# A change to a kernel

A Trainium2 kernel in raw Bass. Each change is traced through the code before it is run; then its result is given, and at the end why.

## The inputs

The reference program's inputs, by name, type and shape:

~~~text
L0_attn_x: float32 [8, 256, 128]
L0_attn_in_w: float32 [256, 128]
L0_attn_in_b: float32 [256]
L0_attn_conv_w: float32 [256, 1, 4]
L0_attn_conv_b: float32 [256]
L0_attn_xp_w: float32 [32, 256]
L0_attn_xp_b: float32 [32]
L0_attn_out_w: float32 [128, 16]
L0_attn_out_b: float32 [128]
L0_ffn_w1_w: float32 [512, 128]
L0_ffn_w1_s: float32 [512]
L0_ffn_w2_w: float32 [512, 128]
L0_ffn_w2_s: float32 [512]
L0_ffn_h1_w: float32 [512, 512]
L0_ffn_h1_s: float32 [512]
L0_ffn_h2_w: float32 [512, 512]
L0_ffn_h2_s: float32 [512]
L0_ffn_w3_w: float32 [128, 512]
L0_ffn_w3_s: float32 [128]
L1_attn_wq: float32 [128, 1024]
L1_attn_wk: float32 [128, 1024]
L1_attn_wv: float32 [128, 1024]
L1_attn_wo: float32 [1024, 128]
L1_attn_W1: float32 [16, 64, 64]
L1_attn_b1: float32 [16, 1, 64]
L1_attn_theta: float32 [16, 64, 1]
L1_attn_theta_bias: float32 [16, 1, 1]
L1_attn_alpha: float32 [64]
L1_attn_gamma: float32 [16, 1, 64]
L1_attn_beta: float32 [16, 1, 64]
L1_ffn_gate_w: float32 [8, 128]
L1_ffn_gate_b: float32 [8]
L1_ffn_w1: float32 [8, 128, 512]
L1_ffn_b1: float32 [8, 512]
L1_ffn_w2: float32 [8, 512, 128]
L1_ffn_b2: float32 [8, 128]
L1_ffn_sw1: float32 [128, 512]
L1_ffn_sb1: float32 [512]
L1_ffn_sw2: float32 [512, 128]
L1_ffn_sb2: float32 [128]
~~~

## The kernel

This version passes the check below. Parts that the changes do not touch are left out, as marked.

~~~python
# ... lines 1 to 3 stand in the diff
F32 = mybir.dt.float32
F32R = mybir.dt.float32r
U32 = mybir.dt.uint32
ALU = mybir.AluOpType
ACT = mybir.ActivationFunctionType
AX_X = mybir.AxisListType.X
P = 128
BATCH, SEQ, D = 8, 256, 128
TOK = BATCH * SEQ
NB = 512
NBLK = TOK // NB
# ... lines 15 to 17 left out
DI, NST, TAPS = 256, 16, 4
DC = DI // P
PAD = TAPS - 1
NH, HD, CH = 16, 64, 64
NCH = SEQ // CH
NQ = NH // 2
QD = NQ * HD
EXP = 8
NE = EXP + 1
# ... lines 27 to 39 stand in the diff
M_CENTER, M_MEAN, M_NEG, M_IDENT = range(4)
class Signal:
    def __init__(self, sem, per):
        self.sem, self.per = sem, per
# ... lines 44 to 47 left out
def build(nc, a, out):
    with ExitStack() as ctx:
        def sb(name, shape, dt=F32):
            return ctx.enter_context(nc.sbuf_tensor(name, shape, dt))
        def sem(name):
            return ctx.enter_context(nc.semaphore(name))
# ... lines 54 to 62 left out
        def mat(n):
            return mats[:, n * P:(n + 1) * P]
        def col(name, k=0, n=1, rows=P):
            return cols[0:rows, COLS[name][0] + k:COLS[name][0] + k + n]
# ... lines 67 to 71 left out
        wq = sb("wq", [P, 2, NH * HD], F32R)
        wk = sb("wk", [P, 2, NH * HD], F32R)
        wt = sb("wt", [P, 2, NH * HD], F32R)
        sw1 = sb("sw1", [P, HID])
        xb_s = sb("xb_s", [P, 2, NB], F32R)
# ... lines 77 to 89 stand in the diff
        w_th, gate_w = gw[:, 0:NH], gw[:, NH:NH + EXP]
        wqo = sb("wqo", [P, D])
        w_init = sb("w_init", [P, QD])
        e_init = sb("e_init", [P, NH * HD])
        gg = sb("gg", [P, NH * HD])
        gb = got[:, 0].rearrange("p k d -> p (k d)")
        xb_t = sb("xb_t", [P, 2, NB], F32R)
# ... lines 97 to 129 left out
        xp_w = xg[:, 1].rearrange("p t d -> p (t d)")[:, 0:DC * 96].rearrange("p (k n) -> p k n", k=DC)
        xp_b = small[0:96, 378:379]
        out_w = xgT[0:NST, 1, P:P + D]
        pstat = small[:, 0:16]
        dev = small[:, 64:80]
        be_wo = small[:, 381:382]
        eps_ln = small[:, 379:381]
# ... lines 137 to 143 stand in the diff
        idf = scratch[:, 896:928].rearrange("p (j e) -> p j e", e=2)
        tsum = scratch[:, 928:944].rearrange("p (j e) -> p j e", e=1)
# ... lines 146 to 148 left out
        table = acc[:, 0:QUADS * 4 * KC * EXP]
        all_ones, lower = acc[:, 0:P], acc[:, P:2 * P]
        ahead, full = acc[:, 1280:1408], acc[:, 1408:1536]
        rows, steps, ends, tiles, bases = (acc[:, 1536 + n:1536 + n + w] for n, w in (
            (0, 4 * QUADS), (64, NT), (80, EXP), (88, EXP), (96, EXP)))
# ... lines 154 to 160 stand in the diff
        WBUF = 5
        def shared(i):
            return got[:, i // 2].rearrange("p k d -> p (k d)")[:, i % 2 * NB:(i % 2 + 1) * NB]
        def wbuf(k):
            n = k % WBUF
            return wtile[:, n] if n < 3 else got[:, n - 1].rearrange("p (a k) d -> p a (k d)", a=2)
# ... lines 167 to 174 stand in the diff
        PREP = 18
        CLOADS = 15 * 16
# ... lines 177 to 204 left out
        x_st = [sem("x_st" + str(i)) for i in range(NBLK)]
        x_ld = sem("x_ld")
        b_cld = signal("b_cld", 16)
# ... lines 208 to 215 stand in the diff
        z_ve = signal("z_ve", 2 * NCH)
        z_r = signal("z_r", 2 * NCH)
# ... lines 218 to 231 left out
        s_out, s_in, s_add = sem("s_out"), sem("s_in"), sem("s_add")
# ... lines 233 to 268 left out
        slot_no = {k: n for n, (k, _, _) in enumerate(slots)}
        last_slot = {n % 7: (s, v) for n, (_, s, v) in enumerate(slots)}
        def slot_bank(*key):
            return bank(2) if key == ("norm", 1, NBLK - 1) else bank(slot_no[key] % 7)
        RING0 = 4
        ring = []
        def ring_pair(kind, i, c, who):
            ring.extend(((kind, i, (c, p)), who) for p in range(2))
        def ring_each(kind, i, who):
            ring.extend(((kind, i, q), who) for q in range(NQ))
# ... lines 279 to 289 stand in the diff
        def ring_tiles(steps):
            for k in steps:
                if k == 0:
                    ring.append((("qt", 0, 0), r_act))
                if k >= 2:
                    ring.append((("y", k - 2, 0), r_act))
                if (k + 1) % 4 == 0 and k + 1 < TILES:
# ... lines 297 to 348 left out
        taken_no = {}
# ... lines 350 to 371 left out
        def _(sp):
# ... lines 373 to 401 left out
            sp.dma_start(wkT, a["wkT"]).then_inc(ld_c, 16)
            sp.dma_start(sw2[:, :, :], a["mw2"][:, EXP * KC:, :]).then_inc(ld_m, 16)
# ... lines 404 to 410 stand in the diff
            sp.wait_ge(b_ctc, 1)
            sp.dma_start(comb_dram, combT_all).then_inc(c_st, 16)
            sp.wait_ge(c_st, 16)
            def comb_of(i):
                if i:
                    sp.wait_ge(t_out.sem, t_out.at(i - 1, 1))
                sp.dma_start(combT[:, :].rearrange("e (j t) -> e j t", t=P),
                             comb_by_e[:, i * NCH:(i + 1) * NCH, :]).then_inc(b_cld.sem, 16)
# ... lines 419 to 424 stand in the diff
                if k >= WBUF:
                    sp.wait_ge(r_pe, ring_no["y", k - WBUF, 0] + 1)
                e = sp.value_load(tile_e[0:1, k:k + 1], min_val=0, max_val=EXP - 1)
                sp.dma_start(wbuf(k)[:, 0], a["mw1"][:, bass.ds(e, 1), :]).then_inc(w_ld[k % WBUF], 16)
                sp.dma_start(wbuf(k)[:, 1].rearrange("p (k d) -> p k d", d=D),
                             a["mw2"].rearrange("p (e k) d -> p e k d", k=KC)[:, bass.ds(e, 1)])\
                    .then_inc(w_ld[k % WBUF], 16)
# ... lines 432 to 437 left out
            sp.wait_ge(x_sc, 2 * NT * 16)
            slots_in(0)
            for k in range(WBUF):
                weights_in(k)
            slots_in(1)
            for k in range(TILES):
                n = k // 4
                if k + WBUF < TILES:
# ... lines 446 to 458 stand in the diff
                elif i + 1 < NBLK:
                    sp.wait_ge(f_add, i)
                else:
                    sp.wait_ge(t_res.sem, t_res.at(i, 1))
                sp.dma_start(out[:, i * NB:(i + 1) * NB], acc[:, i * NB:(i + 1) * NB]).then_inc(t_dma, 16)
            sp.wait_ge(t_dma, NBLK * 16)
        @block.gpsimd
        def _(pool):
# ... lines 467 to 470 left out
            pool.memset(zeros, 0.0).then_inc(zeroed, 1)
# ... lines 472 to 484 left out
            def step(ins):
                done[0] += 1
                ins.then_inc(p_pool, 1)
# ... lines 488 to 500 left out
            def split_tokens(i):
                pool.tensor_copy(xb_s[:, 0], xn[:, i * NB:(i + 1) * NB]).then_inc(b_xs.sem, 1)
                pool.wait_ge(b_xs.sem, b_xs.at(i, 1))
                pool.tensor_tensor(xb_s[:, 1], xn[:, i * NB:(i + 1) * NB], xb_s[:, 0],
                                   ALU.subtract).then_inc(b_xs.sem, 1)
                pool.tensor_scalar(xb_t[:, 0], xn[:, i * NB:(i + 1) * NB], 1.0, None, ALU.add).then_inc(b_xs.sem, 1)
                pool.wait_ge(b_xs.sem, b_xs.at(i, 3))
                pool.tensor_scalar(x_less[:, :], xb_t[:, 0], 1.0, None, ALU.subtract).then_inc(b_xs.sem, 1)
                pool.wait_ge(b_xs.sem, b_xs.at(i, 4))
                pool.tensor_tensor(xb_t[:, 1], xn[:, i * NB:(i + 1) * NB], x_less[:, :],
                                   ALU.subtract).then_inc(b_xs.sem, 1)
            def query_deviations(i, c):
                for p in range(2):
# ... lines 514 to 546 stand in the diff
            split_tokens(0)
            spreads(1, 2)
            spreads(1, 3)
            for i in range(NBLK):
                for c in range(NCH):
# ... lines 552 to 558 left out
                    pool.tensor_tensor(small[:, 64:80], small[:, 16:32],
                                       eta_all[:, (i * NCH + c) * NH:(i * NCH + c + 1) * NH], ALU.mult).then_inc(z_ce, 1)
# ... lines 561 to 572 left out
        def _(pe):
            def open_slot(*key):
                n = slot_no[key]
                if n >= 7:
                    _, s, v = slots[n - 7]
                    pe.wait_ge(s, v)
                return slot_bank(*key)
            def centre(turn, i):
# ... lines 581 to 589 left out
                pe.matmul(bank(7), mat(M_CENTER), x_sb[:, blk(i)], start=True, stop=True).then_inc(ln_centred, 1)
            def squares_mean(turn, i):
# ... lines 592 to 597 left out
                for j in range(NB // P):
                    mm = pe.matmul(to[:, j:j + 1], lsq[:, j * P:(j + 1) * P], mats[:, M_MEAN * P:M_MEAN * P + 1],
                                   start=True, stop=True)
                mm.then_inc(ln_var, 1)
            def spread_over(turn, i):
                pe.wait_ge(ln_dg, norm_no[turn, i] + 1)
                pe.matmul(slot_bank("norm", turn, i), mat(M_MEAN), lsq, start=True, stop=True).then_inc(ln_bc, 1)
            def gates(to, a, z):
                for j in range(a, z):
                    mm = pe.matmul(to[:, (j - a) * (NH + EXP):(j - a + 1) * (NH + EXP)], xn[:, j * P:(j + 1) * P],
                                   gw[:, :], start=True, stop=True)
                mm.then_inc(b_gate, 1)
            def state_inputs(i):
                pe.wait_ge(a_hs.sem, a_hs.at(i, DC))
                to = open_slot("xp", i, 0)[0:96]
                for k in range(DC):
                    mm = pe.matmul(to, xp_w[:, k], hs[:, k], start=(k == 0), stop=(k == DC - 1))
                mm.then_inc(a_xp.sem, 1)
            def folded_weights():
# ... lines 617 to 622 left out
                for q in range(NQ):
                    mm = pe.matmul(to[:, 2 * P:2 * P + NH].rearrange("p (h q) -> p q h", h=2)[:, q],
                                   wkT[:, q], col("theta", 2 * q, 2), start=True, stop=True)
                mm.then_inc(p_pe, 1)
# ... lines 627 to 636 left out
            for i in range(NBLK):
# ... lines 638 to 652 left out
                for k in range(KC):
                    pe.wait_ge(a_u.sem, a_u.at(i, k + 1))
                    for m in range(KC):
                        mm = pe.matmul(to[m], h1[:, k, m * P:(m + 1) * P], u0[:, k],
# ... lines 657 to 663 left out
                for k in range(KC):
                    pe.wait_ge(a_g1.sem, a_g1.at(i, k + 1))
                    for m in range(KC):
                        mm = pe.matmul(to[m], h2[:, k, m * P:(m + 1) * P], g1[:, k],
                                       start=(k == 0), stop=(k == KC - 1), skip_group_check=True)
                        if k == KC - 1:
                            mm.then_inc(a_h2.sem, 1)
# ... lines 671 to 681 left out
                for k in range(KC):
                    pe.wait_ge(a_g2.sem, a_g2.at(i, k + 1))
                    mm = pe.matmul(to, w3[:, k], g2[:, k], start=(k == 0), stop=(k == KC - 1))
                mm.then_inc(a_w3.sem, 1)
# ... lines 686 to 697 left out
            def free(kind, i, which):
                n = ring_no[kind, i, which]
                if n >= 3:
                    k, who = ring[n - 3]
                    pe.wait_ge(who, taken_no[k])
# ... lines 703 to 705 left out
            def product(to, left, right):
                for n, (l, r) in enumerate(((0, 0), (1, 0), (0, 1))):
                    mm = pe.matmul(to, left(l), right(r), start=(n == 0), stop=(n == 2))
                return mm
# ... lines 710 to 724 left out
            def turn(kind, i, c, pair):
                for s in range(2):
                    to = free(kind, i, (c, s))
                    for n in range(4):
                        mm = pe.transpose(to[:, n * P:(n + 1) * P], pair(4 * s + n), mat(M_IDENT))
                    mm.then_inc(r_pe, 1)
# ... lines 731 to 740 left out
            def shared_down(i):
                if i:
                    pe.wait_ge(s_in, i)
                pe.wait_ge(r_act, taken_no["su", i, KC - 1])
                pe.wait_ge(ld_m, 16)
                pe.matmul(bank(7), wqo[:, :], xn[:, i * NB:(i + 1) * NB], start=True, stop=False, skip_group_check=True)
                for f in range(KC):
                    mm = pe.matmul(bank(7), sw2[:, f], hid[:, f], start=False, stop=(f == KC - 1),
                                   skip_group_check=True)
                mm.then_inc(s_out, 1)
            def slots_turned(n):
# ... lines 752 to 758 stand in the diff
                pe.wait_ge(r_act, taken_no["qt", n, 0])
                pe.wait_ge(w_ld[k % WBUF], 32 * (k // WBUF + 1))
                to = free("mu", k, 0)
                for f in range(KC):
                    mm = pe.matmul(to[:, f * P:(f + 1) * P], wbuf(k)[:, 0, f * P:(f + 1) * P],
                                   xgT[:, n % 2, t * P:(t + 1) * P], start=True, stop=True)
                mm.then_inc(r_pe, 1)
            def tile_down(k):
                pe.wait_ge(r_act, taken_no["mu", k, 0])
                to = free("y", k, 0)
                for f in range(KC):
                    mm = pe.matmul(to[:, 0:P], hidt[:, k % 2, f], wbuf(k)[:, 1, f * P:(f + 1) * P],
                                   start=(f == 0), stop=(f == KC - 1))
                mm.then_inc(r_pe, 1)
# ... lines 773 to 783 left out
            def through(to, x, w, i, c, done, first):
                if not first:
                    pe.wait_ge(r_dve, taken_no["w", i, (c if done is q_pe else c - 1, 1)])
                pe.wait_ge(z_bias, 4 * (biased[0] + biased[2]))
                for p in range(2):
                    for q in range(NQ):
                        for b in range(BPB):
# ... lines 791 to 793 left out
                            mm = pe.matmul(ps[64 * b:64 * b + 64, at:at + HD], x[r, q, fr:fr + CH],
                                           w(r, b, q), start=False, stop=True, skip_group_check=True)
                    mm.then_inc(done.sem, 1)
# ... lines 797 to 811 left out
            def keys_through(i, c):
                if c:
                    through(0, xkT, lambda r, b, q: wst[r, b, q * HD:(q + 1) * HD], i, c, z_pe, False)
                else:
                    pe.wait_ge(r_act, taken_no["k", i, NQ - 1])
# ... lines 817 to 823 left out
            def queries_through(i, c):
                if c == 0:
                    pe.wait_ge(r_act, taken_no["q", i, NQ - 1])
                through(2, xqT, lambda r, b, q: wst[r, b, q * HD:(q + 1) * HD], i, c, q_pe, False)
            def updates(i, c):
                pe.wait_ge(r_act, taken_no["kt", i, (c, 1)])
                to = [free("w", i, (c, b)) for b in range(BPB)]
                pe.wait_ge(z_eg.sem, z_eg.at(i, 2 * c + 2))
                for b in range(BPB):
                    for q in range(NQ):
                        for p in range(2):
# ... lines 835 to 837 left out
                            mm = pe.matmul(to[b][64 * p:64 * p + 64, q * HD:(q + 1) * HD],
                                           ktok[r, nat], eg[r, par], start=True, stop=True,
                                           skip_group_check=True)
                    mm.then_inc(r_pe, 1)
# ... lines 842 to 848 left out
            def project_rest(i, a, z):
                pe.wait_ge(r_act, taken_no["v", i, (z - 1, 1)])
                for q in range(NQ):
                    mm = pe.matmul(bank(7)[:, a * P:z * P], wo[:, q], xqT[:, q, a * P:z * P], start=False,
                                   stop=(q == NQ - 1),
                                   skip_group_check=True)
# ... lines 855 to 861 stand in the diff
                return mm
            def routed_out(b):
# ... lines 864 to 868 left out
            def tokens_turned(g):
                to = free("x", 0, g)
                for n in range(4):
                    mm = pe.transpose(to[:, n * P:(n + 1) * P], xn[:, (4 * g + n) * P:(4 * g + n + 1) * P],
                                      mat(M_IDENT))
                mm.then_inc(r_pe, 1)
# ... lines 875 to 880 left out
            def shares_turned():
                pe.wait_ge(b_comb, 1)
                pe.transpose(bank(3)[:, 3 * P:4 * P], comb_all, mat(M_IDENT)).then_inc(b_ct, 1)
# ... lines 884 to 983 left out
        def _(act):
# ... lines 985 to 1001 left out
            for i in range(NBLK):
# ... lines 1003 to 1009 left out
                for m in range(KC):
# ... lines 1011 to 1013 left out
                    act.activation(u0[:, m], slot_bank("w1", i, m), ACT.Silu,
                                   scale=col("w1_s", m)).then_inc(a_silu.sem, 1)
                squared(*ahead_of[0])
                for m in range(KC):
                    act.wait_ge(a_h1.sem, a_h1.at(i, m + 1))
                    act.activation(g1[:, m], slot_bank("h1", i, m), ACT.Gelu,
                                   scale=col("h1_s", m)).then_inc(a_g1.sem, 1)
                spread_in(*ahead_of[0])
                for m in range(DC):
                    act.wait_ge(a_conv.sem, a_conv.at(i, m + 1))
                    act.activation(hs[:, m], conv[:, m], ACT.Silu, bias=col("conv_b", m)).then_inc(a_hs.sem, 1)
# ... lines 1025 to 1029 left out
                act.activation(ssm[0:NST, 1], xp[32:32 + NST], ACT.Identity, bias=xp_b[32:32 + NST]).then_inc(a_ex.sem, 1)
                act.activation(ssm[0:NST, 0], xp[0:NST], ACT.Exp, bias=xp_b[0:NST]).then_inc(a_ex.sem, 1)
                act.activation(ssm[0:NST, 2], xp[64:64 + NST], ACT.Copy).then_inc(a_ex.sem, 1)
                act.wait_ge(a_ex.sem, a_ex.at(i, 1))
                act.activation(ssm[0:NST, 3], ssm[0:NST, 1], ACT.Tanh, scale=0.5).then_inc(a_ex.sem, 1)
                act.wait_ge(a_ex.sem, a_ex.at(i, 2))
                act.activation(ssm[0:NST, 0], ssm[0:NST, 0], ACT.Exp, scale=-1.0).then_inc(a_ex.sem, 1)
# ... lines 1037 to 1040 left out
                for m in range(KC):
                    act.wait_ge(a_h2.sem, a_h2.at(i, m + 1))
                    act.activation(g2[:, m], slot_bank("h2", i, m), ACT.Gelu,
                                   scale=col("h2_s", m)).then_inc(a_g2.sem, 1)
                if len(ahead_of) == 2:
                    spread_in(*ahead_of[1])
                if i == 2:
                    for p in range(2):
                        act.wait_ge(p_pe, p + 2)
                        act.activation(wt[:, 0, p * QD:(p + 1) * QD], slot_bank("wt", 0, p), ACT.Copy).then_inc(w_hi, 1)
            act.wait_ge(p_dve, PREP)
            def take(kind, i, which):
                act.wait_ge(r_pe, ring_no[kind, i, which] + 1)
                return bank(ring_bank((kind, i, which)))
            def keys_in(i, a=0, z=NQ):
                for q in range(a, z):
# ... lines 1057 to 1059 left out
                    act.activation(xkT[:, q], src, ACT.Copy).then_inc(r_act, 1)
            def queries_in(i):
                for q in range(NQ):
                    src = take("q", i, q)
                    act.wait_ge(t_out.sem, t_out.before(i, 1))
                    act.activation(xqT[:, q], src, ACT.Copy).then_inc(r_act, 1)
            def keys_by_token(i, c):
                for p in range(2):
# ... lines 1068 to 1070 left out
                    act.activation(ktok[:, p * QD:(p + 1) * QD], src, ACT.Copy).then_inc(r_act, 1)
            def queries_turned(i, c):
                for s in range(2):
                    act.activation(xqT[:, 4 * s:4 * s + 4, c * P:(c + 1) * P],
                                   take("v", i, (c, s)).rearrange("p (q t) -> p q t", q=4),
                                   ACT.Copy).then_inc(r_act, 1)
            def key_squares(i, c):
                for p in range(2):
                    act.wait_ge(z_pe.sem, z_pe.at(i, 2 * c + p + 1))
                    act.wait_ge(z_eg.sem, z_eg.at(i, 2 * c) if c else z_eg.before(i, 2 * NCH))
                    act.activation(squares(p), qd(bank(p)), ACT.Square, scale=0.125).then_inc(z_sq.sem, 1)
# ... lines 1082 to 1086 left out
            def shared_in(i):
                act.wait_ge(s_out, i + 1)
                act.activation(shared(i), bank(7), ACT.Copy).then_inc(s_in, 1)
            def shared_gelus(i, a=0, z=KC):
                if i and a == 0:
                    act.wait_ge(s_out, i)
                for f in range(a, z):
                    act.activation(hid[:, f], take("su", i, f), ACT.Gelu,
                                   bias=col("b1", EXP * KC + f)).then_inc(r_act, 1)
            def slots_back(n):
# ... lines 1097 to 1099 left out
                act.activation(xgT[:, n % 2], src, ACT.Copy).then_inc(r_act, 1)
            def tile_gelus(k):
# ... lines 1102 to 1106 left out
                for f in range(KC):
                    ins = act.activation(hidt[:, k % 2, f], src[:, f * P:(f + 1) * P], ACT.Gelu,
                                         bias=b1t[:, k * KC + f:k * KC + f + 1])
# ... lines 1110 to 1118 stand in the diff
                        slots_back(0)
                    if k >= 2:
                        tile_back(k - 2)
                    if (k + 1) % 4 == 0 and k + 1 < TILES:
# ... lines 1123 to 1134 stand in the diff
                    if i == 0 and c < 2:
                        for j in range(2):
                            act.wait_ge(x_st[2 * c + j], 16)
                    if c >= 2:
                        act.wait_ge(z_eg.sem, z_eg.at(i, 2 * c - 2))
                    else:
# ... lines 1141 to 1147 stand in the diff
            squared(1, NBLK - 1)
            keys_in(0, 3, NQ)
# ... lines 1150 to 1156 left out
            for i in range(NBLK):
# ... lines 1158 to 1170 left out
                if i == 0:
                    act.wait_ge(b_ct, 1)
                    act.activation(combT_all, bank(3)[:, 3 * P:4 * P], ACT.Copy).then_inc(b_ctc, 1)
# ... lines 1174 to 1176 left out
                    queries_turned(i - 1, 3)
                tiles(steps_of(i, 1, 0, 1))
# ... lines 1179 to 1184 stand in the diff
                    shared_in(2)
                tiles(steps_of(i, 1, 1, 9))
# ... lines 1187 to 1193 left out
                query_squares(i, 1)
                tiles(steps_of(i, 2, 1, 4))
# ... lines 1196 to 1203 stand in the diff
                tiles(steps_of(i, 3, 0, 1))
# ... lines 1205 to 1214 stand in the diff
                    targets_in(i + 1, 0)
                    key_squares(i + 1, 0)
# ... lines 1217 to 1221 left out
        def _(dve):
            tt, ts, stt = dve.tensor_tensor, dve.tensor_scalar, dve.scalar_tensor_tensor
# ... lines 1224 to 1226 left out
            def diagonals(turn, i):
                dve.wait_ge(ln_rs, norm_no[turn, i] + 1)
                for j in range(NB // P):
                    ins = ts(lsq[:, j * P:(j + 1) * P], mat(M_IDENT), dev[:, j:j + 1], float(P), ALU.mult, ALU.mult)
                ins.then_inc(ln_dg, 1)
            def normalised(turn, i):
                dve.wait_ge(ln_rb, norm_no[turn, i] + 1)
                o = xn[:, blk(i)]
                if turn:
                    tt(by_chunk(o), by_batch(bank(7)), by_batch(lsq), ALU.mult).then_inc(ln_out.sem, 1)
                else:
                    tt(o, bank(7), lsq, ALU.mult).then_inc(ln_out.sem, 1)
            done = [0]
            def step(ins):
                done[0] += 1
                ins.then_inc(p_dve, 1)
# ... lines 1243 to 1251 left out
            def scaled_weights():
                for q in range(NQ):
                    ins = ts(wo[:, q], wo[:, q], col("gamma", q), None, ALU.mult)
# ... lines 1255 to 1281 left out
            def best_two(n, a, z):
# ... lines 1283 to 1285 left out
                for j in range(a, z):
                    ins = dve.max(top[:, 8 * j:8 * j + 8], score[:, 8 * j:8 * j + 8])
                link(ins)
                for j in range(a, z):
                    ins = dve.max_index(at_idx[:, j], top[:, 8 * j:8 * j + 8], score[:, 8 * j:8 * j + 8])
                link(ins)
            n_steps = [0]
            def link(ins):
                n_steps[0] += 1
                ins.then_inc(b_step, 1)
                dve.wait_ge(b_step, n_steps[0])
# ... lines 1297 to 1301 left out
            for i in range(NBLK):
# ... lines 1303 to 1307 left out
                for m in range(DC):
# ... lines 1309 to 1312 left out
                    for t in range(1, TAPS):
                        dve.wait_ge(a_step, i * (DC * (TAPS - 1)) + (m * (TAPS - 1) + t))
                        ins = stt(o, hpad[:, m, :, t:t + SEQ], col("conv_w", m * TAPS + t), o, ALU.mult, ALU.add)
# ... lines 1316 to 1367 left out
            def take(kind, i, which):
                dve.wait_ge(r_pe, ring_no[kind, i, which] + 1)
                return bank(ring_bank((kind, i, which)))
# ... lines 1371 to 1393 left out
            def finish(i):
# ... lines 1395 to 1397 left out
                for b in range(BPB):
                    ins = stt(o[:, b], by_chunk(bank(7))[:, b], be_wo[:, 0:1], o[:, b], ALU.add, ALU.add)
# ... lines 1400 to 1416 left out
            def gradients(i, c, past):
                half = (slice(0, QD), slice(QD, 2 * QD))
                eight = (slice(0, 8), slice(8, 16))
                def normal(p):
                    dve.wait_ge(z_r.sem, z_r.at(i, 2 * c + p + 1))
                    tt(qd(xh[:, half[p]]), qd(bank(p)), over_d(rr[:, eight[p]]), ALU.mult).then_inc(z_xh.sem, 1)
# ... lines 1423 to 1425 left out
                def shifted(p):
                    dve.wait_ge(r_act, taken_no["t", i, (c, p)])
# ... lines 1428 to 1441 left out
                def stepped(p):
                    tt(qd(eg[:, half[p]]), qd(gx[:, half[p]]), over_d(ce[:, eight[p]]), ALU.mult).then_inc(z_eg.sem, 1)
                def totalled(p):
# ... lines 1445 to 1448 left out
                    if p == 0:
                        tt(esum[:, ev], past_sum[:, ev], eg[:, ev], ALU.add).then_inc(z_es.sem, 1)
                    else:
                        tt(half_of(esum, 0), half_of(past_sum, 0), half_of(eg, 1), ALU.add)
                        tt(half_of(esum, 1), half_of(past_sum, 1), half_of(eg, 0), ALU.add).then_inc(z_es.sem, 1)
# ... lines 1454 to 1495 left out
            t3 = top.rearrange("p (j e) -> p j e", e=EXP)
# ... lines 1497 to 1501 left out
            for n, hot in ((0, first), (1, second)):
                ins = tt(hot, nos.unsqueeze(1).to_broadcast([P, NT, EXP]),
                         idf[:, :, n:n + 1].to_broadcast([P, NT, EXP]), ALU.is_equal)
            link(ins)
            link(tt(mask.rearrange("p (e j) -> p j e", e=EXP), first, second, ALU.add))
            link(dve.tensor_tensor_scan(within, ahead, mask, 0.0, ALU.mult, ALU.add))
            tt(ahead, within, mask, ALU.subtract).then_inc(b_mask, 1)
# ... lines 1509 to 1514 stand in the diff
                return t.unsqueeze(2).to_broadcast([P, EXP, n])
            dve.wait_ge(b_rank, 1)
            link(tt(by_expert(full), per_expert(bank(2)[:, P:P + EXP], NT),
                    steps.unsqueeze(1).to_broadcast([P, EXP, NT]), ALU.is_gt))
            link(dve.tensor_reduce(tiles, by_expert(full), AX_X, ALU.add))
            link(dve.tensor_tensor_scan(ends, all_ones[:, 0:EXP], tiles, 0.0, ALU.mult, ALU.add))
            link(tt(bases, ends, tiles, ALU.subtract))
            link(stt(by_expert(slot), per_expert(bases, NT), float(P), by_expert(bank(2)[:, 0:P]), ALU.mult, ALU.add))
            slot_of = slot.rearrange("p (e j) -> p j e", e=EXP)
            for n, hot in ((0, first), (1, second)):
                ins = tt(placed[:, n * P:(n + 1) * P].rearrange("p (j e) -> p j e", e=EXP), hot, slot_of, ALU.mult)
            link(ins)
            link(dve.tensor_reduce(posf, placed.rearrange("p (s j e) -> p (s j) e", s=2, e=EXP), AX_X, ALU.add))
            dve.tensor_copy(pos[:, :], posf).then_inc(b_pos, 1)
# ... lines 1529 to 1538 stand in the diff
            by_tile = matched.rearrange("p (t e) -> p t e", e=EXP)
            tables = table.rearrange("p (t f e) -> p t f e", f=KC, e=EXP)
            def over_e(t):
                return t.unsqueeze(2).to_broadcast([P, 4 * QUADS, EXP])
            def tile_experts():
                link(tt(by_tile, over_e(rows), ends.unsqueeze(1).to_broadcast([P, 4 * QUADS, EXP]), ALU.is_gt))
                link(dve.tensor_reduce(expert_of, by_tile, AX_X, ALU.add))
# ... lines 1546 to 1548 left out
            def tile_products(*fs):
                for f in fs:
                    ins = tt(tables[:, :, f], by_tile,
# ... lines 1552 to 1597 left out
def kernel(**v):
# ... lines 1599 to 1618 left out
    packed = {
# ... lines 1620 to 1625 left out
        "b1": np.concatenate([E("b1").reshape(EXP * KC, P), E("sb1").reshape(KC, P)]).T,
        "sb2": E("sb2").reshape(1, P).T,
        "alpha": np.tile(T("alpha"), 2).reshape(P, 1),
# ... lines 1629 to 1634 stand in the diff
    for name, x in packed.items():
        at, n = COLS[name]
# ... lines 1637 to 1672 left out
~~~

## The check

Each version is built for the chip and then run in the instruction-level simulator with its race detector on. The run must end, and the outputs must be finite and agree with the reference within bounds. A version can fail by a data race, a semaphore race, a deadlock, NaN or inf, wrong values, a read of memory that it has not written, or a refusal by the build. The simulator fills memory that was never written with NaN and refuses most reads of bytes that still belong to an earlier tile.

## Change 1, to the kernel above

~~~diff
--- before.py
+++ after.py
@@ -1,3 +1,4 @@
+import itertools
 from contextlib import ExitStack
 import concourse.bass as bass
 from concourse import mybir
@@ -27,13 +28,14 @@
 NT = TOK // P
 QUADS = 10
 SLOTS = QUADS * 4 * P
+ROW = D + 2
 LN_EPS, TTT_EPS, TOPK_EPS = 1e-5, 1e-6, 1e-6
 COLS = {}
 _at = 0
 for _name, _n in (("in_b", DC), ("conv_w", DC * TAPS), ("conv_b", DC), ("w1_s", KC), ("w2_s", KC),
                   ("h1_s", KC), ("h2_s", KC), ("w3_s", 1), ("out_b", 1), ("gamma", NQ), ("beta", NQ),
                   ("b1", NE * KC), ("sb2", 1), ("theta", 2 * NQ), ("alpha", 1), ("inv_index", 1),
-                  ("theta_bias", NH), ("gate_b", EXP), ("expert_no", EXP)):
+                  ("theta_bias", NH), ("gate_b", EXP), ("expert_no", EXP), ("row_no", NT), ("slot_no", 4 * QUADS)):
     COLS[_name] = (_at, _n)
     _at += _n
 NCOLS = _at
@@ -77,13 +79,16 @@
         wo = sb("wo", [P, NQ, D])
         sw2 = sb("sw2", [P, KC, D])
         wtile = sb("wtile", [P, 3, 2, HID])
-        xg = sb("xg", [P, 2, 4, D])
+        xg = sb("xg", [P, 2, 4, ROW])
         xgT = sb("xgT", [P, 2, NB])
         ybuf = sb("ybuf", [P, 2, 4, D])
         got = sb("got", [P, NBLK, 8, D])
         acc = sb("acc", [P, TOK])
         b1t = sb("b1t", [P, QUADS * 4 * KC])
         pos = sb("pos", [P, 2 * NT], U32)
+        slot_row = sb("slot_row", [P, QUADS * 4], U32)
+        slot_share = sb("slot_share", [P, QUADS * 4])
+        row_of = sb("row_of", [P, QUADS * 4])
         tile_e = sb("tile_e", [P, QUADS * 4], U32)
         mb2 = sb("mb2", [EXP, D])
         gw = sb("gw", [P, NH + EXP])
@@ -137,7 +142,7 @@
         lsq = got[:, 1].rearrange("p k d -> p (k d)")[:, 0:NB]
         scratch = got[:, 2].rearrange("p k d -> p (k d)")
         wqT, wkT = (wtile[:, n].rearrange("p a (k d) -> p (a k) d", d=D) for n in range(2))
-        xtok = wtile[:, 0:2].rearrange("p w a (k d) -> p (w a k) d", d=D)
+        xtok = wtile[:, :].rearrange("p w a n -> p (w a n)")[:, 0:NT * ROW].rearrange("p (j d) -> p j d", d=ROW)
         wk_f, wq_f, wv_f = sq2[:, :], sq[:, 0:NH * HD], wst[:, :, :].rearrange("p b n -> p (b n)")
         route = scratch[:, 0:NT * (NH + EXP)].rearrange("p (j w) -> p j w", j=NT)
         score, top, c1_all, idx = (scratch[:, 384 + 128 * n:512 + 128 * n] for n in range(4))
@@ -154,7 +159,7 @@
         expert_of, posf = acc[:, 1664:1664 + 4 * QUADS], sq2[:, 768:768 + 2 * NT]
         matched = acc[:, 1728:1728 + 4 * QUADS * EXP]
         share = small[:, 256:256 + 2 * NT]
-        zeros = ybuf[:, 1, 0]
+        zeros = ybuf[:, 1].rearrange("p t d -> p (t d)")[:, 0:ROW]
         ps = ctx.enter_context(nc.psum_tensor("ps", [P, 8 * NB], F32))
         def bank(n, rows=P, a0=0):
             return ps[a0:a0 + rows, n * NB:(n + 1) * NB]
@@ -167,8 +172,8 @@
         x_dram = nc.dram_tensor("x_dram", (P, TOK), F32, kind="Internal").ap()
         comb_dram = nc.dram_tensor("comb_dram", (NT * EXP, P), F32, kind="Internal").ap()
         comb_by_e = comb_dram.rearrange("(j e) t -> e j t", e=EXP)
-        xs_dram = nc.dram_tensor("xs_dram", (SLOTS, D), F32, kind="Internal").ap()
-        ys_dram = nc.dram_tensor("ys_dram", (SLOTS, D), F32, kind="Internal").ap()
+        xs_dram = nc.dram_tensor("xs_dram", (SLOTS, ROW), F32, kind="Internal").ap()
+        ys_dram = nc.dram_tensor("ys_dram", (SLOTS + 2 * TOK, D), F32, kind="Internal").ap()
         ld_x, ld_small, ld_a, ld_b, ld_c = (sem(n) for n in ("ld_x", "ld_small", "ld_a", "ld_b", "ld_c"))
         ld_m, ld_s, ld_xr = sem("ld_m"), sem("ld_s"), sem("ld_xr")
         P_POOL = 9
@@ -208,8 +213,8 @@
         b_mask, b_rank, b_pos, b_tile, b_bias = (sem(n) for n in ("b_mask", "b_rank", "b_pos", "b_tile", "b_bias"))
         zeroed, z_st = sem("zeroed"), sem("z_st")
         x_sc, g_ld = sem("x_sc"), [sem("g_ld" + str(b)) for b in range(NBLK)]
-        xg_ld, w_ld, y_st = ([sem(n + str(m)) for m in range(k)] for n, k in (("xg_ld", 2), ("w_ld", WBUF), ("y_st", 2)))
-        g_sc = sem("g_sc")
+        xg_ld, w_ld, y_sc = ([sem(n + str(m)) for m in range(k)] for n, k in (("xg_ld", 2), ("w_ld", WBUF), ("y_sc", 8)))
+        x_tag, b_tag = sem("x_tag"), sem("b_tag")
         r_pe, r_act, r_dve = sem("r_pe"), sem("r_act"), sem("r_dve")
         z_pe = signal("z_pe", 2 * NCH)
         z_sq = signal("z_sq", 2 * NCH)
@@ -279,11 +284,19 @@
         def ring_shared(i):
             ring.extend((("su", i, f), r_act) for f in range(KC))
         TILES = 4 * QUADS - 1
-        STEPS = {(0, 3): 5, (1, 0): 4, (1, 1): 1, (1, 2): 6, (1, 3): 5,
-                 (2, 0): 4, (2, 1): 1, (2, 2): 7, (2, 3): 5, (3, 0): 3}
+        STEPS = {(0, 3): 5, (1, 0): 4, (1, 1): 1, (1, 2): 6, (1, 3): 4,
+                 (2, 0): 4, (2, 1): 1, (2, 2): 6, (2, 3): 4, (3, 0): 6}
         assert sum(STEPS.values()) == TILES + 2
         def steps_before(i, c):
             return sum(n for at, n in STEPS.items() if at < (i, c))
+        def section_after(step):
+            return min(at for at in itertools.product(range(NBLK), range(NCH)) if steps_before(*at) > step)
+        tags_at, scatters_at = {}, {}
+        for n in range(QUADS):
+            tags_at.setdefault(max((0, 3), section_after(4 * n - 6)), []).append(n)
+        for k in range(TILES):
+            scatters_at.setdefault(section_after(k + 2), []).append(k)
+        assert max(STEPS.values()) < 8
         def steps_of(i, c, a, z):
             n, at = STEPS.get((i, c), 0), steps_before(i, c)
             return range(at + min(a, n), at + min(z, n))
@@ -404,7 +417,7 @@
             sp.dma_start(sw1[:, :], a["mw1"][:, EXP, :]).then_inc(ld_s, 16)
             sp.wait_ge(zeroed, 1)
             sp.dma_start(xs_dram.rearrange("(t p) d -> p t d", p=P),
-                         zeros.unsqueeze(1).to_broadcast([P, SLOTS // P, D])).then_inc(z_st, 16)
+                         zeros.unsqueeze(1).to_broadcast([P, SLOTS // P, ROW])).then_inc(z_st, 16)
             for i in range(NBLK):
                 sp.wait_ge(a_res.sem, a_res.at(i, 2))
                 sp.dma_start(x_dram[:, blk(i)], x_sb[:, blk(i)]).then_inc(x_st[i], 16)
@@ -419,6 +432,7 @@
             def slots_in(n):
                 if n >= 2:
                     sp.wait_ge(r_act, taken_no["qt", n - 2, 0])
+                    sp.wait_ge(b_tag, 3 * (n - 1))
                 sp.dma_start(xg[:, n % 2], xs_dram[n * 4 * P:(n + 1) * 4 * P].rearrange("(t p) d -> p t d", p=P))\
                     .then_inc(xg_ld[n % 2], 16)
             def weights_in(k):
@@ -446,13 +460,16 @@
                     weights_in(k + WBUF)
                 if k % 4 == 0 and n + 2 < QUADS:
                     slots_in(n + 2)
-                if k % 4 == 3 or k == TILES - 1:
-                    sp.wait_ge(r_act, taken_no["y", k, 0])
-                    sp.dma_start(ys_dram[n * 4 * P:(n + 1) * 4 * P].rearrange("(t p) d -> p t d", p=P),
-                                 ybuf[:, n % 2]).then_inc(y_st[n % 2], 16)
-                    if n in (3, 7):
-                        comb_of(1 if n == 3 else 2)
+                if k in (15, 31):
+                    comb_of(1 if k == 15 else 2)
             comb_of(3)
+            sp.wait_ge(s_add, NBLK)
+            for m in range(8):
+                sp.wait_ge(y_sc[m], 16 * len(range(m, TILES, 8)))
+            for b in range(NBLK):
+                sp.dma_start(got[:, b].rearrange("p (j s) d -> p j s d", s=2),
+                             ys_dram[SLOTS + 2 * NB * b:SLOTS + 2 * NB * (b + 1)].rearrange("(j p s) d -> p j s d", p=P, s=2))\
+                    .then_inc(g_ld[b], 16)
             for i in range(NBLK):
                 if i == 0:
                     sp.wait_ge(r_dve, taken_no["fin", i, 0])
@@ -514,33 +531,48 @@
                     pool.wait_ge(q_ve.sem, q_ve.at(i, 2 * c + p + 1))
                     pool.tensor_tensor(small[:, 240 + 8 * p:248 + 8 * p], small[:, 224 + 8 * p:232 + 8 * p],
                                        small[:, 384:392], ALU.pow).then_inc(q_r.sem, 1)
-            moved = {"out": 0, "in": 0}
-            def scatter_rows(count):
+            moved = [0]
+            def tagged(ins):
+                ins.then_inc(x_tag, 1)
+            def rows_out(count):
                 for _ in range(count):
-                    s, j = divmod(moved["out"], NT)
-                    moved["out"] += 1
-                    if s == 0 and j == 0:
-                        pool.wait_ge(z_st, 16)
-                        pool.wait_ge(b_pos, 1)
-                        pool.wait_ge(r_act, taken_no["x", 0, 3])
+                    s, j = divmod(moved[0], NT)
+                    moved[0] += 1
+                    if j == 0:
+                        if s:
+                            pool.wait_ge(x_sc, NT * 16)
+                            tagged(pool.tensor_scalar(xtok[:, :, D:D + 1], row_of[:, 0:NT].unsqueeze(2), 1.0, None, ALU.add))
+                        else:
+                            pool.wait_ge(z_st, 16)
+                            pool.wait_ge(b_pos, 1)
+                            pool.wait_ge(r_act, taken_no["x", 0, 3])
+                            tagged(pool.tensor_tensor(xtok[:, :, D:D + 1], col("row_no", 0, NT).unsqueeze(2),
+                                                      posf[:, 0:NT].unsqueeze(2), ALU.subtract))
+                            tagged(pool.tensor_tensor(row_of[:, 0:NT], col("row_no", 0, NT), posf[:, NT:2 * NT],
+                                                      ALU.subtract))
+                        tagged(pool.tensor_copy(xtok[:, :, D + 1:ROW], share[:, s * NT:(s + 1) * NT].unsqueeze(2)))
+                        pool.wait_ge(x_tag, 5 if s else 3)
                     pool.indirect_dma_start(xs_dram, bass.IndirectOffsetOnAxis(
                         ap=pos[:, s * NT + j:s * NT + j + 1], axis=0), xtok[:, j, :], None).then_inc(x_sc, 16)
-            def gather_rows(count):
-                for _ in range(count):
-                    b, k = divmod(moved["in"], 8)
-                    moved["in"] += 1
-                    at = (k % 2) * NT + b * 4 + k // 2
-                    if k == 0 and b == 0:
-                        pool.wait_ge(s_add, NBLK)
-                        for n in range(2):
-                            pool.wait_ge(y_st[n], QUADS // 2 * 16)
-                    pool.indirect_dma_start(got[:, b, k, :], None, ys_dram, bass.IndirectOffsetOnAxis(
-                        ap=pos[:, at:at + 1], axis=0)).then_inc(g_ld[b], 16)
+            def slot_tags(n):
+                pool.wait_ge(xg_ld[n % 2], 16 * (n // 2 + 1))
+                pool.tensor_tensor(row_of[:, 4 * n:4 * n + 4], xg[:, n % 2, :, D], col("slot_no", 4 * n, 4),
+                                   ALU.add).then_inc(b_tag, 1)
+                pool.wait_ge(b_tag, 3 * n + 1)
+                pool.tensor_copy(slot_row[:, 4 * n:4 * n + 4], row_of[:, 4 * n:4 * n + 4]).then_inc(b_tag, 1)
+                pool.tensor_copy(slot_share[:, 4 * n:4 * n + 4], xg[:, n % 2, :, D + 1]).then_inc(b_tag, 1)
+            def rows_back(k):
+                pool.wait_ge(b_tag, 3 * (k // 4 + 1))
+                pool.wait_ge(r_act, taken_no["y", k, 0])
+                pool.indirect_dma_start(ys_dram, bass.IndirectOffsetOnAxis(ap=slot_row[:, k:k + 1], axis=0),
+                                        ybuf[:, k // 4 % 2, k % 4], None).then_inc(y_sc[k % 8], 16)
             def rows(i, c):
                 if i == 0:
-                    scatter_rows((12, 12, 8, 0)[c])
-                if i == NBLK - 1:
-                    gather_rows((0, 14, 14, 4)[c])
+                    rows_out((12, 12, 8, 0)[c])
+                for n in tags_at.get((i, c), ()):
+                    slot_tags(n)
+                for k in scatters_at.get((i, c), ()):
+                    rows_back(k)
             for n in range(2, 6):
                 spreads(*norms[n])
             pool.wait_ge(ln_out.sem, ln_out.at(norm_no[1, 0], 1))
@@ -752,7 +784,7 @@
                 pe.wait_ge(xg_ld[n % 2], 16 * (n // 2 + 1))
                 to = free("qt", n, 0)
                 for t in range(4):
-                    mm = pe.transpose(to[:, t * P:(t + 1) * P], xg[:, n % 2, t], mat(M_IDENT))
+                    mm = pe.transpose(to[:, t * P:(t + 1) * P], xg[:, n % 2, t, 0:D], mat(M_IDENT))
                 mm.then_inc(r_pe, 1)
             def tile_up(k):
                 n, t = divmod(k, 4)
@@ -855,7 +887,7 @@
                 if z == NCH:
                     mm.then_inc(t_out.sem, 1)
             def routed_rows(to, b, first):
-                pe.wait_ge(g_sc, b + 1)
+                pe.wait_ge(g_ld[b], 16)
                 for k in range(8):
                     mm = pe.matmul(to[:, k // 2 * P:(k // 2 + 1) * P], got[:, b, k], mat(M_IDENT),
                                    start=(first and k % 2 == 0), stop=(first and k % 2 == 1), skip_group_check=not first)
@@ -1110,9 +1142,12 @@
                 ins.then_inc(r_act, 1)
             def tile_back(k):
                 n, t = divmod(k, 4)
-                if n >= 2 and t == 0:
-                    act.wait_ge(y_st[n % 2], n // 2 * 16)
-                act.activation(ybuf[:, n % 2, t], take("y", k, 0)[:, 0:P], ACT.Copy).then_inc(r_act, 1)
+                if t == 0:
+                    act.wait_ge(b_tag, 3 * (n + 1))
+                if k >= 8:
+                    act.wait_ge(y_sc[k % 8], k // 8 * 16)
+                act.activation(ybuf[:, n % 2, t], take("y", k, 0)[:, 0:P], ACT.Identity,
+                               scale=slot_share[:, k:k + 1]).then_inc(r_act, 1)
             def tiles(steps):
                 for k in steps:
                     if k == 0:
@@ -1123,12 +1158,6 @@
                         slots_back((k + 1) // 4)
                     if k < TILES:
                         tile_gelus(k)
-            def rows_scaled(b):
-                act.wait_ge(g_ld[b], 8 * 16)
-                for k in range(8):
-                    at = (k % 2) * NT + b * 4 + k // 2
-                    ins = act.activation(got[:, b, k], got[:, b, k], ACT.Identity, scale=share[:, at:at + 1])
-                ins.then_inc(g_sc, 1)
             def targets_in(i, c):
                 for p in range(2):
                     src = take("t", i, (c, p))
@@ -1141,7 +1170,7 @@
                         act.wait_ge(z_eg.sem, z_eg.before(i, 2 * NCH - 2 + 2 * c))
                     act.activation(ttok[:, c % 2, p * QD:(p + 1) * QD], src, ACT.Copy).then_inc(r_act, 1)
             def tokens_in(g):
-                act.activation(xtok[:, 4 * g:4 * g + 4].rearrange("p t d -> p (t d)"), take("x", 0, g),
+                act.activation(xtok[:, 4 * g:4 * g + 4, 0:D], take("x", 0, g).rearrange("p (t d) -> p t d", d=D),
                                ACT.Copy).then_inc(r_act, 1)
             act.wait_ge(a_w3.sem, a_w3.at(NBLK - 1, 1))
             keys_in(0, 0, 3)
@@ -1179,6 +1208,7 @@
                 queries_in(i)
                 if i == 0:
                     act.wait_ge(c_st, 16)
+                    act.wait_ge(x_tag, 3)
                 query_squares(i, 0)
                 if i == 0:
                     shared_gelus(2)
@@ -1196,8 +1226,6 @@
                 targets_in(i, 3)
                 if i == 0:
                     shared_in(3)
-                if i == NBLK - 1:
-                    rows_scaled(0)
                 tiles(steps_of(i, 2, 4, 9))
                 key_squares(i, 3)
                 keys_by_token(i, 3)
@@ -1205,10 +1233,6 @@
                 queries_turned(i, 1)
                 query_squares(i, 2)
                 tiles(steps_of(i, 3, 1, 3))
-                if i == NBLK - 1:
-                    rows_scaled(1)
-                    rows_scaled(2)
-                    rows_scaled(3)
                 if i + 1 < NBLK:
                     keys_in(i + 1)
                     tiles(steps_of(i, 3, 3, 4))
@@ -1509,6 +1533,8 @@
             link(tt(tsum, t3[:, :, 0:1], t3[:, :, 1:2], ALU.add))
             link(ts(tsum, tsum, TOPK_EPS, None, ALU.add))
             link(dve.reciprocal(tsum, tsum))
+            share_of = share.rearrange("p (s j) -> p j s", s=2)
+            link(tt(share_of, t3[:, :, 0:2], tsum.to_broadcast([P, NT, 2]), ALU.mult))
             def by_expert(t):
                 return t.rearrange("p (e j) -> p e j", e=EXP)
             def per_expert(t, n):
@@ -1529,10 +1555,8 @@
             ts(eta_all.rearrange("p (j h) -> p j h", h=NH), route[:, :, 0:NH], 1.0, te, ALU.add, ALU.mult)\
                 .then_inc(b_eta, 1)
             def shared_out():
-                share_of = share.rearrange("p (s j) -> p j s", s=2)
                 comb = comb_all.rearrange("p (j e) -> p j e", e=EXP)
                 c1 = c1_all.rearrange("p (j e) -> p j e", e=EXP)
-                link(tt(share_of, t3[:, :, 0:2], tsum.to_broadcast([P, NT, 2]), ALU.mult))
                 tt(comb, first, share_of[:, :, 0:1].to_broadcast([P, NT, EXP]), ALU.mult)
                 link(tt(c1, second, share_of[:, :, 1:2].to_broadcast([P, NT, EXP]), ALU.mult))
                 tt(comb, comb, c1, ALU.add).then_inc(b_comb, 1)
@@ -1629,6 +1653,8 @@
         "inv_index": np.tile(f(1) / np.arange(1, CH + 1, dtype=f), 2).reshape(P, 1),
         "theta_bias": np.broadcast_to(T("theta_bias").reshape(NQ, 2).T.reshape(1, NH), (P, NH)),
         "gate_b": np.broadcast_to(E("gate_b").reshape(1, EXP), (P, EXP)),
+        "row_no": 2 * (P * np.arange(NT, dtype=f)[None] + np.arange(P, dtype=f)[:, None]) + SLOTS,
+        "slot_no": P * np.arange(4 * QUADS, dtype=f)[None] + np.arange(P, dtype=f)[:, None],
         "expert_no": np.broadcast_to(np.arange(EXP, dtype=f).reshape(1, EXP), (P, EXP)),
     }
     cols = np.zeros((P, NCOLS), f)
~~~

### Trace

1. Hunks in order.
- `itertools` import; `ROW = 130`; `cols` gains `row_no` (16) and `slot_no` (40).
- `xg` rows widen to 130; new `slot_row` (U32), `slot_share`, `row_of`, each [128, 40].
- `xtok` becomes [128, 16, 130] over flat `wtile`; `zeros` is 130 wide.
- `xs_dram` rows 130; `ys_dram` gains 4096 rows.
- `y_st[2]`, `g_sc` go; `y_sc[8]`, `x_tag`, `b_tag` come.
- New `STEPS`, `tags_at`, `scatters_at`.
- SP: wider zero fill; `slots_in` waits on `b_tag`; `ys_dram` stores go; four plain loads into `got`.
- Pool: `rows_out` tags rows; `slot_tags`, `rows_back` replace the gathers.
- PE: transposes columns `0:D`; `routed_rows` waits on `g_ld[b]`.
- ACT: `tile_back` scales by `slot_share`; `rows_scaled` goes; wait `x_tag >= 3`.
- DVE: `share_of` computed earlier. Host: the two index tables.

2. Shapes. The old `xtok` held 4·HID = 16·128, so HID = 512, KC = 4. The new one takes 2080 of 3072 elements, 32 of them in `wtile[:, 2]`. The printed writer there is `weights_in(2)`, after `sp.wait_ge(x_sc, 2 * NT * 16)`. Any earlier alias of `wtile[:, 2]` would be in left-out lines. SBUF grows by 64 + 480 + 224 = 768 B per partition; the total cannot be formed.

3. Index arithmetic. Token T = 128j + p has `row_no` = 2T + 5120. For s = 0 the tag is `row_no - pos`; for s = 1 it is `row_no - pos + 1`. The row lands in slot `pos`; `slots_in` puts slot 512n + 128t + p at `xg[p, n%2, t]`, and `slot_no[p, 4n+t]` is that number. So `slot_row` = 5120 + 2T + s, at most 9215, inside 9216 rows. An empty slot has tag 0 and share 0 from the zero fill and writes its own row below 5120. The Trainium skill, "DMA: Bandwidth & Descriptors", requires unique indices within one scatter; they are unique across all 39 scatters. The load reads row 5120 + 1024b + 256j + 2p + s into `got[p, b, 2j+s]`, token 512b + 128j + p, matching the old `at`. With 4096 rows over 8 experts at most 32 + 7 = 39 tiles are occupied, so every row read was written.

4. `rows_out`. For s = 0 three `tagged` instructions, then `x_tag >= 3`; for s = 1 two more, then `>= 5`. Is column D rewritten under a scatter in flight? `pool.wait_ge(x_sc, NT * 16)` stands after exactly 16 issued DMAs and before the 17th, so 256 means all have finished. `posf` and `share` are written on DVE before the `b_pos` increment, each closed by `link`. `posf` lives in `sq2[:, 768:800]`; both pool reads fall in s = 0, and ACT waits `x_tag >= 3` before `query_squares(0, 0)`. The definition of `squares` is left out. `row_of[:, 0:16]` is last read under `x_tag >= 5`, before `slot_tags(0)` overwrites it.

5. Schedule tables. `STEPS` sums to 41 = 39 + 2. `steps_before`: (1,0) 5, (1,1) 9, (1,2) 10, (1,3) 16, (2,0) 20, (2,1) 24, (2,2) 25, (2,3) 31, (3,0) 35, (3,1) 41. Tags: n = 0,1 at (0,3); 2 at (1,0); 3 at (1,1); 4,5 at (1,3); 6 at (2,0); 7 at (2,1); 8,9 at (2,3). Scatters: k = 0–2 (1,0); 3–6 (1,1); 7 (1,2); 8–13 (1,3); 14–17 (2,0); 18–21 (2,1); 22 (2,2); 23–28 (2,3); 29–32 (3,0); 33–38 (3,1). The section-0 ranges that must now cover 6 steps at (3,0) are left out.

6. Can pool wait on something later than its section? `rows_back(k)` needs ACT step k + 2, earlier by construction. `slot_tags(m)` needs `slots_in(m)`, issued at SP's k = 4m − 8 after `weights_in(k + 5)`, which waits for PE's y of tile 4m − 8, step 4m − 6: the argument of `section_after`. For m = 5: step 14, in (1,2), ahead of (1,3). `b_tag >= 3 * (n - 1)` is the count after `slot_tags(n - 2)`, which pool has passed by then. It also keeps the reload of `xg[:, n % 2]` behind pool's reads.

7. Can ACT wait on pool's later sections? `tile_back(4n)` at step 4n + 2 needs tags n: n = 0, step 2 in (0,3), tags (0,3); n = 2, step 10 in (1,2), tags (1,0); n = 4, step 18 in (1,3), tags (1,3); n = 8, step 34 in (2,3), tags (2,3); n = 9, step 38 in (3,0), tags (2,3). `y_sc`: k = 8 needs scatter 0; k = 16, step 18, needs scatter 8 in (1,3); k = 38, step 40 in (3,0), needs scatter 30 in (3,0). Never a later section, several times the same one. On ACT `key_squares(i, 3)` and `query_squares(i, 2)` precede `steps_of(i, 3, 1, 3)`, which holds step 18. The place of `rows(i, c)` in pool's loop is left out; the printed lines show no cycle.

8. `comb_of`. `comb_of(1)` follows PE's y of tile 15, step 17, second step of (1,3) as before. `comb_of(2)` follows step 33, formerly first and now third of (2,3), so it falls in the group `steps_of(i, 3, 1, 3)`, where block 1's step 17 already sits. The dropped `r_act` wait guarded `ybuf`; `combT` keeps its `t_out` wait.

9. `y_sc` counts. The DMA page warns against two DMAs in flight on one semaphore. Scatter k waits for ACT's y k, which waited `y_sc[k % 8] >= k // 8 * 16`, so one is in flight per semaphore, and `ybuf[:, k//4%2, k%4]` is free of scatter k − 8. SP's totals are 80 for m = 0–6 and 64 for m = 7, equal to the scatters issued. `slot_row` and `slot_share` are read after `b_tag >= 3 * (n + 1)` on both engines.

10. Loads into `got`. `got[:, 0:2]` are released by `s_add >= NBLK`. `got[:, 2:4]` are weight buffers; all `y_sc` totals imply every `tile_back`, hence every `tile_down`. PE reads after `g_ld[b] >= 16`, one DMA each, which replaces the waits lost with `rows_scaled`.

11. Operands. Pool's new compute operands, among them `xtok`, `cols`, `sq2`, `small`, `xg`, `row_of`, `slot_row` and `slot_share`, are all SBUF; integers up to 9215 are exact in fp32. On the fp32-to-U32 copy on GpSimd the Trainium skill does not say. ACT's `scale` is a [128, 1] fp32 pointer, which the Trainium skill, "ScalarE: Activation LUTs", allows. In `shared_out` the two remaining `tt` before `link` read `share_of`, linked long before, and the final add follows that `link`. The extra `zeros` columns in `ybuf[:, 1, 1]` are overwritten at k = 5, behind `z_st` through `x_sc`, `xg_ld` and `b_tag`.

12. Weighing. No printed line gives a certain fault. The open points are the same-section waits of step 7 (deadlock), 768 B of space and the pool cast (refusal), and unseen aliases of `sq2` and `wtile[:, 2]` (race). The riskiest new access is the reuse of `ybuf` under a scatter, closed by `act.wait_ge(y_sc[k % 8], k // 8 * 16)`. The version is expected to pass.

Verdict before the run: it passes the check (chance of passing: 64 in 100).

### Result

The version passed the check.

## Why change 1 passed

A near version failed with a data race:

~~~text
RaceCondition: Single-core race (core 0)
WRITE(ys_dram) without proper synchronization with prior op WRITE(ys_dram) that updates y_sc0 to 16, but this WRITE only waited on y_sc0 >= 0. Both are SDMA packets (numbered per (queue, engine) ring, over the whole run, in the order their producers registered them): prior is packets on SWDGE queue 0 (qPoolDynamic) engines 0,1,2,3,4,5,6,7,8,9,10,11,12,13,14,15 (#32 on engine 0); current is packets on SWDGE queue 0 (qPoolDynamic) engines 0,1,2,3,4,5,6,7,8,9,10,11,12,13,14,15 (#33 on engine 0): the two DMAs spray these bytes over their engines differently (or the simulator does not know which en [cut]
[cut]
~~~

From that version to this one (the hunks that bear on the fault; 4 others are left out):

~~~diff
--- before.py
+++ after.py
@@ -36,5 +36,5 @@
                   ("h1_s", KC), ("h2_s", KC), ("w3_s", 1), ("out_b", 1), ("gamma", NQ), ("beta", NQ),
                   ("b1", NE * KC), ("sb2", 1), ("theta", 2 * NQ), ("alpha", 1), ("inv_index", 1),
-                  ("theta_bias", NH), ("gate_b", EXP), ("expert_no", EXP), ("row_no", NT)):
+                  ("theta_bias", NH), ("gate_b", EXP), ("expert_no", EXP), ("row_no", NT), ("slot_no", 4 * QUADS)):
     COLS[_name] = (_at, _n)
     _at += _n
@@ -173,5 +174,5 @@
         comb_by_e = comb_dram.rearrange("(j e) t -> e j t", e=EXP)
         xs_dram = nc.dram_tensor("xs_dram", (SLOTS, ROW), F32, kind="Internal").ap()
-        ys_dram = nc.dram_tensor("ys_dram", (1 + 2 * TOK, D), F32, kind="Internal").ap()
+        ys_dram = nc.dram_tensor("ys_dram", (SLOTS + 2 * TOK, D), F32, kind="Internal").ap()
         ld_x, ld_small, ld_a, ld_b, ld_c = (sem(n) for n in ("ld_x", "ld_small", "ld_a", "ld_b", "ld_c"))
         ld_m, ld_s, ld_xr = sem("ld_m"), sem("ld_s"), sem("ld_xr")
@@ -468,5 +469,5 @@
             for b in range(NBLK):
                 sp.dma_start(got[:, b].rearrange("p (j s) d -> p j s d", s=2),
-                             ys_dram[1 + 2 * NB * b:1 + 2 * NB * (b + 1)].rearrange("(j p s) d -> p j s d", p=P, s=2))\
+                             ys_dram[SLOTS + 2 * NB * b:SLOTS + 2 * NB * (b + 1)].rearrange("(j p s) d -> p j s d", p=P, s=2))\
                     .then_inc(g_ld[b], 16)
             for i in range(NBLK):
@@ -541,20 +542,26 @@
                         if s:
                             pool.wait_ge(x_sc, NT * 16)
-                            tagged(pool.tensor_scalar(xtok[:, :, D:D + 1], xtok[:, :, D:D + 1], 1.0, None, ALU.add))
+                            tagged(pool.tensor_scalar(xtok[:, :, D:D + 1], row_of[:, 0:NT].unsqueeze(2), 1.0, None, ALU.add))
                         else:
                             pool.wait_ge(z_st, 16)
                             pool.wait_ge(b_pos, 1)
                             pool.wait_ge(r_act, taken_no["x", 0, 3])
-                            tagged(pool.tensor_copy(xtok[:, :, D:D + 1], col("row_no", 0, NT).unsqueeze(2)))
+                            tagged(pool.tensor_tensor(xtok[:, :, D:D + 1], col("row_no", 0, NT).unsqueeze(2),
+                                                      posf[:, 0:NT].unsqueeze(2), ALU.subtract))
+                            tagged(pool.tensor_tensor(row_of[:, 0:NT], col("row_no", 0, NT), posf[:, NT:2 * NT],
+                                                      ALU.subtract))
                         tagged(pool.tensor_copy(xtok[:, :, D + 1:ROW], share[:, s * NT:(s + 1) * NT].unsqueeze(2)))
-                        pool.wait_ge(x_tag, 2 * (s + 1))
+                        pool.wait_ge(x_tag, 5 if s else 3)
                     pool.indirect_dma_start(xs_dram, bass.IndirectOffsetOnAxis(
                         ap=pos[:, s * NT + j:s * NT + j + 1], axis=0), xtok[:, j, :], None).then_inc(x_sc, 16)
             def slot_tags(n):
                 pool.wait_ge(xg_ld[n % 2], 16 * (n // 2 + 1))
-                pool.tensor_copy(slot_row[:, 4 * n:4 * n + 4], xg[:, n % 2, :, D]).then_inc(b_tag, 1)
+                pool.tensor_tensor(row_of[:, 4 * n:4 * n + 4], xg[:, n % 2, :, D], col("slot_no", 4 * n, 4),
+                                   ALU.add).then_inc(b_tag, 1)
+                pool.wait_ge(b_tag, 3 * n + 1)
+                pool.tensor_copy(slot_row[:, 4 * n:4 * n + 4], row_of[:, 4 * n:4 * n + 4]).then_inc(b_tag, 1)
                 pool.tensor_copy(slot_share[:, 4 * n:4 * n + 4], xg[:, n % 2, :, D + 1]).then_inc(b_tag, 1)
             def rows_back(k):
-                pool.wait_ge(b_tag, 2 * (k // 4 + 1))
+                pool.wait_ge(b_tag, 3 * (k // 4 + 1))
                 pool.wait_ge(r_act, taken_no["y", k, 0])
                 pool.indirect_dma_start(ys_dram, bass.IndirectOffsetOnAxis(ap=slot_row[:, k:k + 1], axis=0),
@@ -1646,5 +1654,6 @@
         "theta_bias": np.broadcast_to(T("theta_bias").reshape(NQ, 2).T.reshape(1, NH), (P, NH)),
         "gate_b": np.broadcast_to(E("gate_b").reshape(1, EXP), (P, EXP)),
-        "row_no": 2 * (P * np.arange(NT, dtype=f)[None] + np.arange(P, dtype=f)[:, None]) + 1,
+        "row_no": 2 * (P * np.arange(NT, dtype=f)[None] + np.arange(P, dtype=f)[:, None]) + SLOTS,
+        "slot_no": P * np.arange(4 * QUADS, dtype=f)[None] + np.arange(P, dtype=f)[:, None],
         "expert_no": np.broadcast_to(np.arange(EXP, dtype=f).reshape(1, EXP), (P, EXP)),
     }
~~~

The change could most easily have broken at the destination rows of empty slots in `rows_back`. The zero fill leaves tag 0 in column `D` of every slot that no token reaches. In the near version `slot_tags` copied that tag straight into `slot_row`, so every empty slot of every tile scattered to row 0 of `ys_dram`. Scatter k waits on `b_tag` and `r_act`; of the other scatters, those up to k − 8 are sure to have finished, through ACT's `y_sc` waits taken in order, but the one just before it is not. The message names a write of `ys_dram` that follows one updating `y_sc0` to 16 while waiting only on `y_sc0 >= 0`: the prior one is scatter 0, the only one that raises `y_sc0` to 16, and the other is likely its neighbour. Filled slots had distinct rows from 1 up, so row 0 is the only row that two scatters could share.

This version stores the tag relative to the slot, `col("row_no", 0, NT)` minus `posf`, and `slot_tags` adds `col("slot_no", 4 * n, 4)` back. A filled slot gets 5120 + 2T + s, an empty one its own slot number below 5120, so no two scatters share a row and none needs ordering against another.

The rule is in the Trainium skill, "DMA: Bandwidth & Descriptors": the same queue does not order two DMAs, and scatter indices must be unique within one DMA. The message agrees. In the near version row 0 was never loaded back; harm on a chip is not run.

The trace in hindsight. Step 3 decided it: an empty slot writes its own row below 5120, so rows are unique across all 39 scatters. Step 8 holds as well: SP issues `comb_of(2)` at k = 31 after `weights_in(36)`, which waits for y of tile 31, and that y is step 33. 

Steps 2, 4, 5 and 7 rested on left-out lines: aliases of `wtile[:, 2]`, `squares`, the section-0 ranges and the place of `rows(i, c)`. The pass settles, for the build and the simulator, the same-section waits, the 768 B and the cast to U32.

To carry over. When a gather is replaced by indirect scatters over padded slots, compute the destination row of an empty slot as well as a filled one, and check that rows are unique within each scatter and across scatters that no semaphore wait orders.
